# A change to a kernel

A Trainium2 kernel in raw Bass. Each change is traced through the code before it is run; then its result is given, and at the end why.

## The inputs

The reference program's inputs, by name, type and shape:

~~~text
L0_attn_x: float32 [4, 1024, 128]
L0_attn_slope_rate: float32 [8, 1, 1]
L0_attn_qkvu_w: float32 [512, 128]
L0_attn_qkvu_b: float32 [512]
L0_attn_out_w: float32 [128, 128]
L0_attn_out_b: float32 [128]
L0_attn_theta: float32 [8, 1, 16]
L0_ffn_wqkv: float32 [2, 128, 1536]
L0_ffn_q_scale: float32 [2, 64]
L0_ffn_k_scale: float32 [2, 64]
L0_ffn_wo: float32 [2, 512, 128]
L0_ffn_ln_g: float32 [2, 128]
L0_ffn_ln_b: float32 [2, 128]
L0_ffn_w1: float32 [2, 128, 682]
L0_ffn_b1: float32 [2, 682]
L0_ffn_w2: float32 [2, 341, 128]
L0_ffn_b2: float32 [2, 128]
L1_attn_wave_w: float32 [16, 128]
L1_attn_wave_b: float32 [16]
L1_attn_kernel_w: float32 [512, 128]
L1_attn_kernel_b: float32 [512]
L1_attn_out_w: float32 [128, 128]
L1_ffn_gate_w: float32 [128, 8]
L1_ffn_gate_b: float32 [8]
L1_ffn_w1: float32 [8, 128, 128]
L1_ffn_b1: float32 [8, 128]
L1_ffn_w2: float32 [8, 128, 128]
L1_ffn_b2: float32 [8, 128]
L1_ffn_w3: float32 [8, 128, 128]
L1_ffn_b3: float32 [8, 128]
~~~

## The kernel

This version passes the check below. Parts that the changes do not touch are left out, as marked.

~~~python
import math
from contextlib import ExitStack
import concourse.bass as bass
from concourse import mybir
F32 = mybir.dt.float32
BF16 = mybir.dt.bfloat16
I32 = mybir.dt.int32
U32 = mybir.dt.uint32
ALU = mybir.AluOpType
ACT = mybir.ActivationFunctionType
AXX = mybir.AxisListType.X
P = 128
B, N, D = 4, 1024, 128
T = N // P
BLK = 512
J = N // BLK
TB = BLK // P
LN_EPS = 1e-5
H, HD = 8, 16
G = 2
RMS_EPS = 1e-6
TWO_PI_HI, TWO_PI_MID, TWO_PI_LO = 6.28125, 0.0019350051879882812, 3.0199159819e-07
PI_IN = 3.1415925
ROUND = 12582912.0
LAYERS, HB, DH, WIN = 2, 8, 64, 64
INNER = HB * DH
PAIRS = HB // 2
HID = int(D * 4 * 2 / 3)
FB = -(-HID // P)
FW = [min(P, HID - P * i) for i in range(FB)]
HALF = P // 2
MASKED = -1e30
S, KS = 33, 64
CW = 2 * H + H * S
SC = 3
NCH = S // SC
CHUNKS = T * NCH
BCH = TB * NCH
GB = 5
LAG = 2
AHEAD_CHUNKS = 9
HALF_TABLE = 2 * NCH - 1
E_ = 8
EARLY = B - 1
def ap3(tensor_ap, dims):
    return bass.AP(tensor=tensor_ap.tensor, offset=tensor_ap.offset, ap=[tensor_ap.ap[0]] + [list(d) for d in dims])
def plan(steps):
    where, nxt, turns = {}, {}, {}
    for part_, b, what, *a in steps:
        for key, pool in KEYS[part_][what](*a):
            i = nxt.get(pool, 0)
            bank = pool[i % len(pool)]
            nxt[pool] = i + 1
            where[(b, *key)] = (bank, turns.get(bank, 0))
            turns[bank] = turns.get(bank, 0) + 1
    return where, turns
PROJ, SCORE, TURN, CB = ("pa", "pb"), ("sc",), ("ta", "tb"), ("c0", "c1")
PERIOD = 29.0
OPENING, LATE_OPENING, TAIL_AT = 7.0, 4.0, 22.0
SECOND_LAYER = 9.0
AT = {
# ... lines 62 to 65 left out
DENSE = (0.5, 0.59, 0.8)
HEAD_AT, GATHER_AT, GATHER_END = 20.8, 22.8, 44.0
NEXT_AT, NEXT_GATHER, NEXT_END = 17.3, 18.98, 20.78
SUM_LAG = 0.4
NORMS = (0, 1, 2, 3, 4, 6, 5, 7)
def norm_steps(m):
    return [("mean", m), ("var", m)]
def feed_forward_steps(l, j):
    return norm_steps(2 + 2 * l + j) + [("ff", l, j, f) for f in range(FB)] + [("down", l, j)]
def opening_steps():
    steps = [("zero",), ("xT",)] + [("kq", i) for i in range(2 * J * G)] + [("vu",), ("kt",), ("u",), ("KV",), ("E", 0), ("E", 1), ("heads", 0), ("E", 2), ("heads", 1)]
    steps += [("square", 0), ("E", 3), ("heads", 2), ("rms", 0), ("heads", 3), ("y", 0), ("square", 1), ("ao", 0), ("rms", 1), ("mean", 0), ("y", 1), ("var", 0), ("ao", 1)]
    return steps + [("mean", 1), ("shift", 0, 0), ("var", 1), ("shift", 0, 1)]
# ... lines 79 to 81 left out
    for i, step in enumerate(opening):
# ... lines 83 to 88 left out
        for what, phase in at.items():
# ... lines 90 to 106 left out
    for i, step in enumerate(steps[:HEAD]):
        out.append((NEXT_AT + (NEXT_GATHER - NEXT_AT) * i / HEAD, step))
    for i, step in enumerate(late):
# ... lines 110 to 119 left out
def schedule(e):
    out = []
    for b in range(B):
        out += [(PERIOD * b + time, ("first", b, *step)) for time, step in first_times(e)]
        out += [(PERIOD * b + time, ("second", b, *step)) for time, step in second_times() if b < B - 1 or time < TAIL_AT]
    return [step for _, step in sorted(out, key=lambda x: x[0])] + tail_steps()
def when(what, *a):
    if what == "w":
        return NCH * (a[0] - 1) + NCH // 2
    return BCH * (a[0] + 1) - 1 if what in ("cT", "co") else a[0]
def second_head(j):
    return [("x2t", j)] + [("wk", t) for t in range(TB * j, TB * (j + 1))] + [("pos", j)]
def second_steps():
    steps = second_head(0) + [("w", 0)]
    for n in range(CHUNKS + LAG):
        if n < CHUNKS:
            steps.append(("g", n))
            if n % NCH == NCH // 2 and n // NCH + 1 < T:
                steps.append(("w", n // NCH + 1))
        if n >= LAG:
            steps.append(("acc", n - LAG))
            if (n - LAG + 1) % BCH == 0:
                j = (n - LAG) // BCH
                steps += [("cT", j), ("co", j)]
        if n == HALF_TABLE - GB:
            steps += second_head(1)
    return steps
HEAD = 2 + TB + 1
CLEAR = 12
QE = E_ * EARLY * J
QL = QE + E_
QA = QL + E_
def expert_part(q):
    if q < QE:
        e, k = divmod(q, EARLY * J)
        return e, k // J, k % J
    return (q - QE) % E_, EARLY, (q - QE) // E_
def gating_steps(m):
    return [("x3T", m, j) for j in range(J)] + [("lg", m, j) for j in range(J)] + [("soft", m), ("rank", m), ("iT", m)]
def moe_steps(q0, q1, stages):
    out = []
    for q in range(q0, q1 + len(stages) - 1):
        for lag, what in enumerate(stages):
            if q0 <= q - lag < q1:
                out.append((what, q - lag))
    return out
def merge(main, side):
    out, done = [], 0
    for i, step in enumerate(main):
        out.append(step)
        while done < len(side) and (done + 1) * len(main) <= (i + 1) * len(side):
            out.append(side[done])
            done += 1
    return out + side[done:]
def tail_steps():
    late = second_head(1)
    done = {step for time, step in second_times() if time < TAIL_AT}
    second = [("second", B - 1, *x) for x in late + [x for x in second_steps() if x not in late] if x not in done]
    beside = [s for m in range(EARLY) for s in gating_steps(m)] + moe_steps(0, QE, ("h1", "h2", "y", "vs"))
    beside += [("x3T", EARLY, 0), ("lg", EARLY, 0)] + moe_steps(QE, QL, ("h1", "h2", "y"))
    last = moe_steps(QL, QA, ("h1", "h2", "y"))
    behind = [("x3T", EARLY, 1), ("lg", EARLY, 1)] + last[:3] + [("soft", EARLY), ("rank", EARLY)] + last[3:]
    behind += [("vs", q) for q in range(QE, QA)] + [("iT", EARLY)]
    h = len([x for x in late if x not in done])
    k = len(second) - CLEAR
    return second[:h] + merge(second[h:k], [("moe", B, *x) for x in beside]) + second[k:] + [("moe", B, *x) for x in behind]
FIRST_KEYS = {
    "xT": lambda: [(("xT", j), PROJ) for j in range(J)],
    "kq": lambda i: [(("kq", i), PROJ)],
    "zero": lambda: [],
    "vu": lambda: [(("vu", j), PROJ) for j in range(J)],
    "u": lambda: [(("u", j), PROJ) for j in range(J)],
# ... lines 192 to 214 left out
SECOND_KEYS = {
# ... lines 216 to 219 left out
    "co": lambda j: [(("co", j), ("c1",))],
}
MOE_BANKS = ("pa", "pb", "ta", "tb")
FINAL = ("c0", "c1", "pa", "pb", "ta", "tb", "c0", "c1")
MOE_KEYS = {
    "soft": lambda m: [(("pT", m), MOE_BANKS)],
    "rank": lambda m: [],
    "iT": lambda m: [(("iT", m, j), MOE_BANKS) for j in range(J)],
    **{k: (lambda k: lambda *i: [((k, *i), MOE_BANKS)])(k) for k in ("x3T", "lg", "h1", "h2", "y")},
    "vs": lambda q: [],
}
KEYS = {"first": FIRST_KEYS, "second": SECOND_KEYS, "moe": MOE_KEYS}
def build(nc, A):
    where, turns = plan(schedule("pe"))
    with ExitStack() as ctx:
        def sb(name, shape, dt=F32):
            return ctx.enter_context(nc.sbuf_tensor(name, shape, dt))
        psum = {n: ctx.enter_context(nc.psum_tensor(n, [P, BLK], F32)) for n in ("pa", "pb", "ta", "tb", "c0", "c1")}
        psum["sc"] = ctx.enter_context(nc.psum_tensor("sc", [P, 2, BLK], F32))
# ... lines 239 to 269 left out
        def col(i, rows=P):
            return cols[0:rows, i:i + 1]
# ... lines 272 to 279 left out
        keyT = sb("keyT", [P, 2, 2, PAIRS, HALF])
# ... lines 281 to 283 left out
        SIZE_A, SIZE_C = 11264, 9632
# ... lines 285 to 287 left out
        def part(which, *shape):
            n = 1
            for s in shape:
                n *= s
            at = used[which]
            used[which] = at + n
            v = (pool_c if which == "c" else pool_a)[:, at:at + n]
            if len(shape) == 1:
                return v
            names = " ".join(f"d{i}" for i in range(len(shape)))
            return v.rearrange(f"p ({names}) -> p {names}", **{f"d{i}": s for i, s in enumerate(shape)})
# ... lines 299 to 305 left out
        KV = part("a", T, D)
# ... lines 307 to 316 left out
        PT = part("b", 2, PAIRS, 2, P)
        otok = part("b", INNER)
        oT = part("b", 4, BLK)
        h2 = part("b", BLK)
# ... lines 321 to 343 left out
        x3 = x2tok
# ... lines 345 to 347 left out
        prT, wt = (gates[:, k].rearrange("p m (t e) -> p m t e", t=T) for k in (2, 3))
        fin = pool_c[:, 0:B * N].rearrange("p (t d) -> p t d", d=D)
# ... lines 350 to 352 left out
        frs, fnb, ftmp = few[:, 8:10, :], few[:, 10, :], few[:, 11, :]
        x3T = pool_a[:, 5 * N:9 * N].rearrange("p (m n) -> p m n", m=B)
# ... lines 355 to 360 left out
        vm = vmix.rearrange("p a h d -> p (a h d)")
        def ys(q):
            if QE <= q < QL:
                return ys8[:, q - QE, :]
            return csy[:, (q - QL) % 4, :] if q >= QL + 4 else ys4[:, (q - QL if q >= QL else q) % 4, :]
        def indT(m, at, n):
            return (vm[0:E_] if m == EARLY else wq[0:E_, N * m:N * (m + 1)])[:, at:at + n]
        mw = rot.rearrange("p l t a w c -> p l (t a w c)").rearrange("p l (e i d) -> p (l e) i d", i=4, d=D)
        rk1 = lnc[:, 0, :].rearrange("p (t e f) -> p t e f", t=T, e=E_)
        rk2 = lnc[:, 1, :].rearrange("p (t e f) -> p t e f", t=T, e=E_)
        def lgS(m):
            return (x1, xb)[m % 2][0:E_, 1:1 + N]
        vacc = sb("vacc", [P, E_])
        v8 = sb("v8", [E_, D])
        assert max(used["a"], used["b"]) <= SIZE_A and used["c"] <= SIZE_C, used
        posr = pool_c[:, 0:N]
        ang = pool_c[:, N:3 * N].rearrange("p (g n) -> p g n", g=G)
        kk = pool_c[:, 3 * N:5 * N].rearrange("p (g n) -> p g n", g=G)
        rbase = pool_c[:, 5 * N:7 * N].rearrange("p (t c) -> p t c", t=T)
        qkscale = pool_c[:, 7 * N:7 * N + 512].rearrange("p (l c) -> p l c", l=LAYERS)
        tri = pool_c[:, 8 * N:8 * N + P]
        table = nc.dram_tensor("rows_of_x2", (N + 1, 2 * D), F32, kind="Internal").ap()
        x3_dram = nc.dram_tensor("x3_of_all", (B * N, D), F32, kind="Internal").ap()
        PER = {
            "x_loaded": 16, "a_rot": 8, "a_scan": 16, "a_state": 2, "a_zero": 1, "a_att": 1, "a_square": 2, "a_rstd": 2, "a_y": 3,
            "a_ln_square": 2, "a_ln_rstd": 2, "a_ln_out": 2, "ln_square": 6, "ln_rstd": 6, "ln_out": 6,
            "b_shift": 8, "b_square": 32, "b_ss": 32, "b_rn": 32, "b_cos": 16, "b_sin": 32, "b_qk": 16,
            "b_max": 16, "b_recip": 16, "b_mix0": 256, "b_mix1": 256, "b_newton": 48, "c_newton": 8, "f_shift": 9, "f_edge": 1, "f_hn": 4, "f_res": 2,
            "c_silu": 2, "c_act": 4, "c_pos": 26, "c_w": T, "c_table0": 48, "c_table1": 48, "c_prod": CHUNKS, "c_acc": CHUNKS - J,
            **{f"c_gather{i}": 16 * SC * -(-(CHUNKS - i) // GB) for i in range(GB)},
            "c_z": 2, "c_bn": 16, "c_rstd": 4, "c_x3": 8, "c_saved0": 16, "c_saved1": 16,
        }
        SEM = {n: ctx.enter_context(nc.semaphore(n)) for n in PER}
        MOE = {n: ctx.enter_context(nc.semaphore(f"d_{n}")) for n in ("x3", "max", "exp", "rank", "relu", "experts", "sum")}
        filled = {n: ctx.enter_context(nc.semaphore(f"{n}_filled")) for n in psum}
        drained = {n: ctx.enter_context(nc.semaphore(f"{n}_drained")) for n in psum}
        loaded0 = ctx.enter_context(nc.semaphore("first_weights_loaded"))
        loaded = ctx.enter_context(nc.semaphore("weights_loaded"))
        setup = {n: ctx.enter_context(nc.semaphore(f"setup_{n}")) for n in ("dve", "act", "pool", "ready")}
        last = {n: ctx.enter_context(nc.semaphore(f"final_{n}")) for n in ("filled", "vacc", "turned", "v8", "bn", "rstd", "newton", "out_a", "out_v", "stored")}
        def reach(eng, sem, value):
            if not isinstance(value, int) or value > 0:
                eng.wait_ge(sem, value)
                if not isinstance(value, int) and eng in (nc.gpsimd, nc.sync):
                    apart(eng)
        def apart(eng):
            eng.nop(nofuse=True)
        def norm(name, m):
            return ("a_" if m < 2 else "") + "ln_" + name, NORMS.index(m) - (0 if m < 2 else 2)
        def wait_norm(eng, name, m, b):
            sem, n = norm(name, m)
            wait(eng, sem, b, n + 1)
        def wait(eng, name, b, n):
            reach(eng, SEM[name], b * PER[name] + n)
        def wait_filled(eng, key, b):
            if b < 0:
                return
            bank, n = where[(b, *key)]
            reach(eng, filled[bank], n + 1)
            return psum[bank]
        def wait_drained(eng, key, b):
            if b >= 0:
                bank, n = where[(b, *key)]
                reach(eng, drained[bank], n + 1)
        def wait_free(eng, key, b):
            bank, n = where[(b, *key)]
            reach(eng, drained[bank], n)
            return psum[bank]
        def full(key, b):
            return filled[where[(b, *key)][0]]
        def empty(key, b):
            return drained[where[(b, *key)][0]]
        def moe_filled(eng, *key):
            return wait_filled(eng, key, B)
        def moe_drained(eng, *key):
            wait_drained(eng, key, B)
        def moe_free(eng, *key):
            return wait_free(eng, key, B)
        def moe_full(*key):
            return full(key, B)
        def moe_empty(*key):
            return empty(key, B)
        def run(eng, first, second, moe, order="pe"):
            for part_, b, *s in schedule(order):
                if part_ == "first":
                    first(b, *s)
                elif part_ == "second":
                    second(b, *s)
                else:
                    moe(*s)
        def chunk_added(eng, b, n):
            if n % BCH == BCH - 1:
                wait_filled(eng, ("sum", n // BCH), b)
            else:
                wait(eng, "c_acc", b, n + 1 - n // BCH)
        def attention_half(eng, b, j):
            if j:
                return wait_filled(eng, ("att",), b)[:, j, :]
            wait(eng, "a_att", b, 1)
            return psum["sc"][:, 0, :]
        def gel(l, j, f):
            return (lnc, lnq)[f % 2][:, (2 + 2 * l + j) % 2, :]
# ... lines 463 to 465 left out
        def at_start(b):
            return isinstance(b, int) and b == 0
        block = ctx.enter_context(nc.Block())
        @block.sync
        def _(sp):
            sp.wait_ge(setup["ready"], 1)
            def first(b, what, *a):
                if what == "xT" and not at_start(b):
                    wait(sp, "a_y", b - 1, 3)
                    sp.dma_start(xtok[:], A["batch"](A["x"], b)).then_inc(SEM["x_loaded"], 16)
                elif what == "v":
                    l, n = a
                    wait_drained(sp, ("vp", l, n), b)
                    i = T * l + n
                    for rows, at in ((slice(0, HALF), i % 3), (slice(HALF, P), (i + 1) % 3)):
                        sp.dma_start(vmix[rows, at], vring[rows, n % 2]).then_inc(SEM[f"b_mix{n % 2}"], 16)
            def second(b, what, *a):
                if what == "x2t":
                    j, = a
                    wait_drained(sp, ("x2t", j), b)
                    wait(sp, "c_prod", b, 0)
                    landed, half = SEM[f"c_table{j}"], x2tok[:, TB * j:TB * (j + 1), :]
                    rows = table[:, D:2 * D]
                    sp.dma_start(table[1 + BLK * j:1 + BLK * (j + 1), 0:D].rearrange("(t p) d -> p t d", p=P), half).then_inc(landed, 16)
                    sp.dma_start(rows[BLK * j:BLK * (j + 1)].rearrange("(t p) d -> p t d", p=P), half).then_inc(landed, 16)
                    if j == 0:
                        sp.dma_start(table[0:1, 0:D], x2tok[0:1, 0, :]).then_inc(landed, 16)
                    else:
                        sp.dma_start(rows[N:N + 1], x2tok[P - 1:P, T - 1, :]).then_inc(landed, 16)
                elif what == "co":
                    j, = a
                    wait(sp, "c_x3", b, TB * (j + 1))
                    sp.dma_start(A["batch"](A["flat"](x3_dram), b)[:, TB * j:TB * (j + 1), :], x3[:, TB * j:TB * (j + 1), :]).then_inc(SEM[f"c_saved{j}"], 16)
            def load_x3(m):
                for j in range(J):
                    sp.wait_ge(SEM[f"c_saved{j}"], 16 * (m + 1))
                if m:
                    moe_filled(sp, "x3T", m - 1, J - 1)
                else:
                    wait(sp, "a_y", B - 1, 3)
                sp.dma_start(xtok[:], A["batch"](x3_dram, m)).then_inc(MOE["x3"], 16)
            def moe(what, *a):
                if what == "x3T" and a == (0, 0):
                    load_x3(0)
                    wait(sp, "b_qk", B - 1, LAYERS * T)
                    for e in range(E_):
                        sp.dma_start(mw[:, e, 0:3, :], A["experts"][e]).then_inc(MOE["experts"], 16)
                        sp.dma_start(mw[:, e, 3, :], A["everywhere"](A["b3"], D * e, D)).then_inc(MOE["experts"], 16)
                elif what == "x3T" and a[1] == J - 1 and a[0] + 1 < EARLY:
                    load_x3(a[0] + 1)
            for dst, src in weight_loads[:n_first]:
                sp.dma_start(dst, src).then_inc(loaded0, 16)
            sp.dma_start(xtok[:], A["batch"](A["x"], 0)).then_inc(SEM["x_loaded"], 16)
            for dst, src in weight_loads[n_first:]:
                sp.dma_start(dst, src).then_inc(loaded, 16)
            run(sp, first, second, moe)
            for i in range(B * J):
                sp.wait_ge(last["out_v" if i % 2 else "out_a"], TB * (i // 2 + 1))
                sp.dma_start(A["outv"](i), fin[:, TB * i:TB * (i + 1), :]).then_inc(last["stored"], 16)
            for j in range(J):
                sp.wait_ge(SEM[f"c_saved{j}"], 16 * B)
            sp.wait_ge(last["stored"], 16 * B * J)
        @block.gpsimd
        def _(pool):
            pool.sem_inc(setup["ready"], 1)
            nc.gpsimd.memset(x1[:, 0:1], 0.0)
            nc.gpsimd.memset(xb[:, 0:1], 0.0)
            nc.gpsimd.memset(xm[:, 0:1], 0.0)
            nc.gpsimd.memset(keyT[:], 0.0)
            nc.gpsimd.memset(none[:], 0.0)
            nc.gpsimd.memset(vmix[:], 0.0)
            nc.gpsimd.memset(vacc[:], 0.0)
            nc.gpsimd.memset(meanw[:], 1.0 / D).then_inc(setup["pool"], 1)
            pool.wait_ge(setup["pool"], 1)
            def first(b, what, *a):
                if what == "zero":
                    wait_filled(pool, ("O", LAYERS - 1, T - 1), b - 1)
                    nc.gpsimd.memset(vp[:], 0.0).then_inc(SEM["a_zero"], 1)
            def gather(b, n):
                if n == 0:
                    wait(pool, "c_table0", b, 48)
                if n % BCH == 0:
                    wait(pool, "c_pos", b, 13 * (n // BCH + 1))
                if n == HALF_TABLE:
                    wait(pool, "c_table1", b, 48)
                if n >= GB:
                    chunk_added(pool, b, n - GB)
                else:
                    chunk_added(pool, b - 1, CHUNKS - 1 - (CHUNKS - 1 - n) % GB)
                t, c = divmod(n, NCH)
                for s in range(SC):
                    pool.indirect_dma_start(
                        gat[:, n % GB, s, :], None, table,
                        bass.IndirectOffsetOnAxis(ap=idx[:, t, SC * c + s:SC * c + s + 1], axis=0),
                    ).then_inc(SEM[f"c_gather{n % GB}"], 16)
            def second(b, what, *a):
                if what == "pos" and a[0] == 0:
                    for n in range(GB - 1):
                        gather(b, n)
                elif what == "w":
                    t, = a
                    wait(pool, "c_pos", b, 13 * (t // TB + 1))
                    wait(pool, "c_prod", b - (t < 2), NCH * (t - 1 + (T if t < 2 else 0)))
                    for c in range(2):
                        ins = nc.gpsimd.tensor_tensor(
                            wlh[:, t % 2, :, c, :], ap3(wk[:, t, 2 * H:], [[1, S], [S, H]]),
                            ap3(frac[:, S * t:, c], [[2, S], [0, H]]), ALU.mult)
                    ins.then_inc(SEM["c_w"], 1)
                elif what == "g":
                    n = a[0] + GB - 1
                    if n < CHUNKS:
                        gather(b, n)
            def moe(what, *a):
                pass
            run(pool, first, second, moe)
        @block.scalar
        def _(act):
            act.wait_ge(setup["ready"], 1)
            act.wait_ge(loaded0, 16 * n_first)
            def angles():
                act.wait_ge(setup["dve"], 8)
                for g in range(G):
                    nc.scalar.activation(csT[:, g, :], ang[:, g, :], ACT.Sin).then_inc(setup["act"], 1)
            def decays():
                act.wait_ge(loaded, 16 * n_loads)
                for h in range(H):
                    nc.scalar.activation(emask[:, h % 4, h // 4, :], tri, ACT.Exp, scale=slope[:, h:h + 1])
                nc.scalar.activation(es[:], slope_c[:], ACT.Exp).then_inc(setup["act"], 1)
            def log_exp():
                nc.scalar.preload_act_table_set("natural_log_exp_and_others")
            def copy_out(key, dst, b, view=None):
                src = wait_filled(act, key, b)
                nc.scalar.copy(dst, src[:, :] if view is None else view(src)).then_inc(empty(key, b), 1)
            def tiles(n):
                return lambda s: s[:, :].rearrange("p (a b) -> p a b", a=n)
# ... lines 601 to 723 left out
            def moe(what, *a):
# ... lines 725 to 728 left out
                elif what == "lg":
                    m, j = a
                    src = moe_filled(act, "lg", m, j)
                    if j == 0 and m >= 2:
                        moe_filled(act, "pT", m - 2)
                    nc.scalar.activation(lgS(m)[:, BLK * j:BLK * (j + 1)], src[0:E_, :], ACT.Identity, bias=gb[:]).then_inc(moe_empty("lg", m, j), 1)
                elif what == "soft":
                    m, = a
                    act.wait_ge(MOE["max"], 3 * m + 1)
                    nc.scalar.activation(lgS(m), lgS(m), ACT.Exp, bias=lgs[:, m, 0:1], accum_out=lgs[:, m, 1:2]).then_inc(MOE["exp"], 1)
                elif what == "iT":
                    m, = a
                    for j in range(J):
                        src = moe_filled(act, "iT", m, j)
                        nc.scalar.copy(indT(m, BLK * j, BLK), src[0:E_, :]).then_inc(moe_empty("iT", m, j), 1)
                elif what == "h1":
                    q, = a
                    src = moe_filled(act, "h1", q)
                    nc.scalar.activation(h1s[:, q % 2, :], src[:, :], ACT.Relu, bias=col(C1 + expert_part(q)[0])).then_inc(moe_empty("h1", q), 1)
                elif what == "h2":
                    q, = a
                    src = moe_filled(act, "h2", q)
                    nc.scalar.activation(h2s[:, q % 2, :], src[:, :], ACT.Relu, bias=col(C2 + expert_part(q)[0])).then_inc(moe_empty("h2", q), 1)
                elif what == "y":
                    q, = a
                    moe_drained(act, "y", q)
                    nc.scalar.activation(ys(q), ys(q), ACT.Relu).then_inc(MOE["relu"], 1)
            def token_rstd(sem, stats, logs, at):
                ts = slice(at, at + TB)
                stats()
                nc.scalar.activation(rst[:, 0, ts], mv[:, ts, 1], ACT.Ln, bias=col(EPS)).then_inc(sem, 1)
                logs()
                nc.scalar.activation(rst[:, 1, ts], rst[:, 0, ts], ACT.Exp, scale=-0.5).then_inc(sem, 1)
            run(act, first, second, moe, "act")
            for g in range(B):
                ts = slice(T * g, T * (g + 1))
                act.wait_ge(last["bn"], 2 * T * (g + 1))
                nc.scalar.activation(frs[:, 0, ts], fmv[:, ts, 1], ACT.Ln, bias=col(EPS)).then_inc(last["rstd"], 1)
                act.wait_ge(last["rstd"], 2 * g + 1)
                nc.scalar.activation(frs[:, 1, ts], frs[:, 0, ts], ACT.Exp, scale=-0.5).then_inc(last["rstd"], 1)
                act.wait_ge(last["newton"], 5 * (g + 1))
                for t in range(TB):
                    i = T * g + t
                    nc.scalar.activation(fin[:, i, :], psum[FINAL[2 * g]][:, P * t:P * (t + 1)], ACT.Identity, bias=fnb[:, i:i + 1],
                                         scale=frs[:, 1, i:i + 1]).then_inc(last["out_a"], 1)
        @block.vector
        def _(dve):
            V = nc.vector
            dve.wait_ge(setup["ready"], 1)
            dve.wait_ge(loaded0, 16 * n_first)
            for g in range(G):
                V.tensor_scalar(ang[:, g, :], posr, col(TH + g), None, ALU.mult)
            V.tensor_copy(identb[:], ident[:]).then_inc(setup["dve"], 1)
# ... lines 782 to 790 left out
            dve.wait_ge(setup["dve"], 7)
            V.tensor_scalar(ang[:, :, :], ang[:, :, :], -PI_IN, None, ALU.max).then_inc(setup["dve"], 1)
            def shift(dst, src, j, sem):
                V.tensor_copy(dst[0:64], src[0:64, 1 + BLK * j:1 + BLK * (j + 1)]).then_inc(SEM[sem], 1)
                V.tensor_copy(dst[64:P], src[64:P, BLK * j:BLK * (j + 1)]).then_inc(SEM[sem], 1)
            def block_of(x, j):
                return x[:, 1 + BLK * j:1 + BLK * (j + 1)]
            def polish(r, x, t, sem, done):
                V.scalar_tensor_tensor(t, x, -0.5, r, ALU.mult, ALU.mult).then_inc(sem, 1)
                done(1)
                V.tensor_tensor(t, t, r, ALU.mult).then_inc(sem, 1)
                done(2)
                V.scalar_tensor_tensor(r, t, 1.5, r, ALU.add, ALU.mult).then_inc(sem, 1)
                done(3)
# ... lines 805 to 966 left out
            def normalize(b, l, t):
                i = T * l + t
                wait(dve, "b_rn", b, 2 * i + 2)
                polish(ssq[:, t % 2, 1, :], ssq[:, t % 2, 0, :], newt[:, 0:16], SEM["b_newton"], lambda k: wait(dve, "b_newton", b, 3 * i + k))
                for w, key in enumerate((("qp", l, t), ("kp", l, t))):
                    src = wait_filled(dve, key, b)
                    V.tensor_tensor(qn[:, w], src[:, :].rearrange("p (h d) -> p h d", h=HB),
                                    ap3(ssq[:, t % 2, 1, HB * w:HB * (w + 1)], [[1, HB], [0, DH]]), ALU.mult).then_inc(empty(key, b), 1)
# ... lines 975 to 988 left out
            def token_polish(at, sem, done):
                ts = slice(at, at + TB)
                V.tensor_scalar(rst[:, 0, ts], mv[:, ts, 1], LN_EPS, None, ALU.add).then_inc(sem, 1)
                done(1)
                polish(rst[:, 1, ts], rst[:, 0, ts], newt[:, 0:TB], sem, lambda k: done(1 + k))
            def second(b, what, *a):
# ... lines 995 to 1010 left out
                elif what == "co":
# ... lines 1012 to 1024 left out
                    for t in range(TB * j, TB * (j + 1)):
                        V.tensor_scalar(x3[:, t, :], zc[:, t % TB, :], mv[:, t, 0:1], rst[:, 1, t:t + 1], ALU.subtract, ALU.mult).then_inc(SEM["c_x3"], 1)
            def moe(what, *a):
                if what == "soft":
                    m, = a
                    moe_drained(dve, "lg", m, J - 1)
                    V.tensor_reduce(lgs[:, m, 0:1], lgS(m), AXX, ALU.max, negate=True).then_inc(MOE["max"], 1)
                    dve.wait_ge(MOE["exp"], m + 1)
                    V.reciprocal(lgs[:, m, 2:3], lgs[:, m, 1:2]).then_inc(MOE["max"], 1)
                    dve.wait_ge(MOE["max"], 3 * m + 2)
                    V.tensor_scalar(lgS(m), lgS(m), lgs[:, m, 2:3], None, ALU.mult).then_inc(MOE["max"], 1)
                    src = moe_filled(dve, "pT", m)
                    V.tensor_copy(prT[:, m], src[:, 0:T * E_].rearrange("p (t e) -> p t e", t=T)).then_inc(moe_empty("pT", m), 1)
                elif what == "rank":
                    ranks(*a)
                elif what == "y":
                    q, = a
                    src = moe_filled(dve, "y", q)
                    V.tensor_tensor(ys(q).rearrange("p (t c) -> p t c", t=TB), src[:, :].rearrange("p (t c) -> p t c", t=TB),
                                    ap3(mw[:, expert_part(q)[0], 3, :], [[0, TB], [1, D]]), ALU.add).then_inc(moe_empty("y", q), 1)
            def positions(b, j):
                ts = slice(TB * j, TB * (j + 1))
                p4, l4, f4 = pos[:, ts], lo[:, ts], frac.rearrange("p (t s) c -> p t s c", t=T)[:, ts]
                wait(dve, "c_act", b, 2 * (j + 1))
                wait(dve, "c_w", b - 1, TB * (j + 1))
                def step(i, ins):
                    ins.then_inc(SEM["c_pos"], 1)
                    wait(dve, "c_pos", b, 13 * j + i)
                def spread(k):
                    return ap3(fp[:, k, ts], [[1, TB], [0, S]])
                step(1, V.tensor_reduce(fp[:, 0, ts], sgt[:, 0, ts], AXX, ALU.add))
                step(2, V.tensor_reduce(fp[:, 1, ts], sgt[:, 1, ts], AXX, ALU.add))
                step(3, V.tensor_scalar(fp[:, 2, ts], fp[:, 0, ts], 15.0 / H, 1.0, ALU.mult, ALU.add))
                step(4, V.scalar_tensor_tensor(fp[:, 3, ts], fp[:, 1, ts], 16.0 / H, base[:, ts], ALU.mult, ALU.add))
                step(5, V.tensor_tensor(p4, ap3(sidx[:], [[0, TB], [1, S]]), spread(2), ALU.mult))
                step(6, V.tensor_tensor(p4, p4, spread(3), ALU.add))
                step(7, V.tensor_scalar(p4, p4, 0.0, N - 1.0, ALU.max, ALU.min))
                step(8, V.tensor_scalar(l4, p4, ROUND, ROUND, ALU.add, ALU.subtract))
                step(9, V.tensor_tensor(f4[:, :, :, 0], l4, p4, ALU.is_gt))
                step(10, V.tensor_tensor(l4, l4, f4[:, :, :, 0], ALU.subtract))
                step(11, V.tensor_tensor(f4[:, :, :, 1], p4, l4, ALU.subtract))
                step(12, V.tensor_scalar(f4[:, :, :, 0], f4[:, :, :, 1], -1.0, 1.0, ALU.mult, ALU.add))
                wait(dve, f"c_gather{(BCH * (j + 1) - 1) % GB}", b - 1, 16 * SC * ((BCH * (j + 1) - 1) // GB + 1))
                V.tensor_scalar(idx[:, ts], l4, 1.0, None, ALU.add).then_inc(SEM["c_pos"], 1)
            def ranks(m):
                other = ap3(prT[:, m], [[E_, T], [0, E_], [1, E_]])
                own = ap3(prT[:, m], [[E_, T], [1, E_], [0, E_]])
                moe_drained(dve, "pT", m)
                def step(i, ins):
                    ins.then_inc(MOE["rank"], 1)
                    dve.wait_ge(MOE["rank"], 7 * m + i)
                step(1, V.tensor_tensor(rk1, other, own, ALU.is_gt))
                step(2, V.tensor_tensor(rk2, other, own, ALU.is_equal))
                step(3, V.tensor_tensor(rk2, rk2, ap3(ties[:], [[0, T], [E_, E_], [1, E_]]), ALU.mult))
                step(4, V.tensor_tensor(rk1, rk1, rk2, ALU.add))
                step(5, V.tensor_reduce(cnt[:, m], rk1.rearrange("p t e f -> p (t e) f"), AXX, ALU.add))
                step(6, V.tensor_scalar(ind[:, m], cnt[:, m], 1.5, None, ALU.is_lt))
                V.tensor_tensor(wt[:, m], ind[:, m].rearrange("p (t e) -> p t e", t=T), prT[:, m], ALU.mult).then_inc(MOE["rank"], 1)
            run(dve, first, second, moe, "dve")
            dve.wait_ge(MOE["sum"], 1)
            V.tensor_copy(vacc[:], psum["sc"][:, 0, 0:E_]).then_inc(last["vacc"], 1)
            dve.wait_ge(last["turned"], 1)
            V.tensor_copy(v8[:], psum["sc"][0:E_, 1, 0:D]).then_inc(last["v8"], 1)
            def final_bank(i):
                return psum[FINAL[i // TB]][:, P * (i % TB):P * (i % TB + 1)]
            def final_stats(g):
                dve.wait_ge(last["filled"], g + 1)
                for i in range(T * g, T * (g + 1)):
                    V.bn_stats(fbn[:, i, :], final_bank(i)).then_inc(last["bn"], 1)
                dve.wait_ge(last["bn"], 2 * T * g + T)
                for i in range(T * g, T * (g + 1)):
                    V.bn_aggr(fmv[:, i, :], fbn[:, i, :]).then_inc(last["bn"], 1)
            def final_norm(g):
                ts = slice(T * g, T * (g + 1))
                dve.wait_ge(last["rstd"], 2 * g + 2)
                V.tensor_scalar(frs[:, 0, ts], fmv[:, ts, 1], LN_EPS, None, ALU.add).then_inc(last["newton"], 1)
                dve.wait_ge(last["newton"], 5 * g + 1)
                polish(frs[:, 1, ts], frs[:, 0, ts], ftmp[:, ts], last["newton"], lambda k: dve.wait_ge(last["newton"], 5 * g + 1 + k))
                V.scalar_tensor_tensor(fnb[:, ts], fmv[:, ts, 0], -1.0, frs[:, 1, ts], ALU.mult, ALU.mult).then_inc(last["newton"], 1)
                for i in range(T * g + TB, T * (g + 1)):
                    V.tensor_scalar(fin[:, i, :], final_bank(i), fmv[:, i, 0:1], frs[:, 1, i:i + 1], ALU.subtract, ALU.mult).then_inc(last["out_v"], 1)
            for g in range(B):
                final_stats(g)
                if g:
                    final_norm(g - 1)
            final_norm(B - 1)
        @block.tensor
        def _(pe):
            pe.wait_ge(setup["ready"], 1)
# ... lines 1114 to 1116 left out
            PE = nc.tensor
            mm = PE.matmul
            def turn_tiles(out, src, n=TB):
                for i in range(n):
                    ins = PE.transpose(out[:, P * i:P * (i + 1)], src(i), ident[:])
                return ins
            def first(b, what, *a):
# ... lines 1124 to 1128 left out
                elif what == "kq":
# ... lines 1130 to 1134 left out
                    out = wait_free(pe, ("kq", i), b)
                    mm(out[:, :], wkq[:, w, P * g:P * (g + 1)], xin[:, BLK * j:BLK * (j + 1)], start=True, stop=True).then_inc(full(("kq", i), b), 1)
                elif what == "vu":
                    if at_start(b):
# ... lines 1139 to 1294 left out
            def block_of(x, j):
                return x[:, 1 + BLK * j:1 + BLK * (j + 1)]
# ... lines 1297 to 1341 left out
            def moe(what, *a):
# ... lines 1343 to 1349 left out
                    turn_tiles(out, lambda i: (xtok if m < EARLY else x3)[:, TB * j + i, :]).then_inc(moe_full("x3T", m, j), 1)
                elif what == "lg":
# ... lines 1352 to 1354 left out
                    out = moe_free(pe, "lg", m, j)
                    mm(out[0:E_, :], gw[:], x3T[:, m, BLK * j:BLK * (j + 1)], start=True, stop=True).then_inc(moe_full("lg", m, j), 1)
                elif what == "soft":
                    m, = a
                    pe.wait_ge(MOE["max"], 3 * m + 3)
                    out = moe_free(pe, "pT", m)
                    apart(pe)
# ... lines 1362 to 1364 left out
                elif what == "iT":
                    m, = a
                    pe.wait_ge(MOE["rank"], 7 * (m + 1))
                    for j in range(J):
                        out = moe_free(pe, "iT", m, j)
                        for i in range(TB):
                            t = TB * j + i
                            ins = PE.transpose(out[0:E_, P * i:P * (i + 1)], ind[:, m, E_ * t:E_ * (t + 1)], ident[:])
                        ins.then_inc(moe_full("iT", m, j), 1)
                elif what in ("h1", "h2", "y", "vs"):
                    expert(what, *a)
            def expert(what, q):
                e, m, j = expert_part(q)
                if what == "h1":
                    if q == 0:
                        pe.wait_ge(MOE["experts"], 32 * E_)
                elif what == "h2":
                    moe_drained(pe, "h1", q)
# ... lines 1383 to 1385 left out
                    apart(pe)
                else:
                    if q == 0:
                        pe.wait_ge(drained["sc"], turns["sc"])
                    pe.wait_ge(MOE["rank"], 7 * (m + 1))
                    pe.wait_ge(MOE["relu"], q + 1)
                if what == "vs":
                    for i in range(TB):
                        ins = mm(psum["sc"][:, 0, e:e + 1], ys(q)[:, P * i:P * (i + 1)], wt[:, m, TB * j + i, e:e + 1],
                                 start=(q == 0 and i == 0), stop=(q == QA - 1 and i == TB - 1), skip_group_check=True)
                    if q == QA - 1:
                        ins.then_inc(MOE["sum"], 1)
                    return
                out = moe_free(pe, what, q)
                if what == "h1":
                    ins = mm(out[:, :], mw[:, e, 0, :], x3T[:, m, BLK * j:BLK * (j + 1)], start=True, stop=True)
                elif what == "h2":
                    ins = mm(out[:, :], mw[:, e, 1, :], h1s[:, q % 2, :], start=True, stop=True)
                else:
                    for i in range(TB):
                        ins = mm(out[:, P * i:P * (i + 1)], h2s[:, q % 2, P * i:P * (i + 1)], mw[:, e, 2, :], start=True, stop=True)
                ins.then_inc(moe_full(what, q), 1)
            run(pe, first, second, moe)
            def final_tiles(g):
                return [(psum[FINAL[2 * g + j]][:, P * i:P * (i + 1)], BLK * j + P * i) for j in range(J) for i in range(TB)]
            def final_rows(g):
                for out, at in final_tiles(g):
                    PE.matmul(out, x3T[:, g, at:at + P], ident[:], start=(at % BLK == 0), stop=False, is_transpose=True, skip_group_check=True)
            def final_sums(g):
                for out, at in final_tiles(g):
                    ins = mm(out, indT(g, at, P), v8[:], start=False, stop=(at % BLK == BLK - P), skip_group_check=True)
                ins.then_inc(last["filled"], 1)
            for c in CB:
                pe.wait_ge(drained[c], turns[c])
            for bank in MOE_BANKS:
                pe.wait_ge(drained[bank], turns[bank])
            final_rows(0)
            pe.wait_ge(last["vacc"], 1)
            PE.transpose(psum["sc"][0:E_, 1, 0:D], vacc[:], ident[:]).then_inc(last["turned"], 1)
            final_rows(1)
            final_rows(2)
            pe.wait_ge(last["v8"], 1)
            for g in range(B):
                if g == B - 1:
                    pe.wait_ge(last["out_a"], TB)
                    pe.wait_ge(last["out_v"], TB)
                    final_rows(g)
                final_sums(g)
def kernel(**inputs):
    import numpy as np
    import concourse.bacc as _bacc
    from concourse.bass_utils import run_bass_kernel_spmd as _run
    f = lambda n: np.ascontiguousarray(np.asarray(inputs[n]))
    c = np.ascontiguousarray
    rows = np.array([(4 * g + r) * HD + d for g in range(G) for r in range(4) for _ in range(2) for d in range(HD)])
# ... lines 1441 to 1450 left out
    def pad(a, n, axis):
        width = [(0, 0)] * a.ndim
        width[axis] = (0, n - a.shape[axis])
        return np.pad(a, width)
# ... lines 1455 to 1468 left out
    phase = np.tile(np.repeat(np.array([np.pi / 2, 0.0], np.float32), HD), 4).reshape(P, 1)
    ones = np.ones((P, 1), np.float32)
# ... lines 1471 to 1487 left out
    sc = bs[None, :] ** power[:, None]
    sc = np.concatenate([sc, sc], -1)
# ... lines 1490 to 1508 left out
    for name, a in host.items():
        arrays[f"in_{name}"] = a
        dram[name] = nc.dram_tensor(f"in_{name}", a.shape, mybir.dt.from_np(a.dtype), kind="ExternalInput").ap()
    out = nc.dram_tensor("out", (B, N, D), F32, kind="ExternalOutput").ap()
    def everywhere(row, n):
        return bass.AP(tensor=row.tensor, offset=row.offset, ap=[[0, P], [1, n]])
# ... lines 1515 to 1528 left out
    def batch_of(t, b):
        rows_ = t[b * N:(b + 1) * N] if isinstance(b, int) else t[bass.ds(b * N, N)]
        return rows_.rearrange("(t p) d -> p t d", p=P)
    A = {"x": dram["x"].rearrange("b n d -> (b n) d"), "loads": loads, "batch": batch_of, "flat": lambda t: t,
# ... lines 1533 to 1539 left out
~~~

## The check

Each version is built for the chip and then run in the instruction-level simulator with its race detector on. The run must end, and the outputs must be finite and agree with the reference within bounds. A version can fail by a data race, a semaphore race, a deadlock, NaN or inf, wrong values, a read of memory that it has not written, or a refusal by the build. The simulator fills memory that was never written with NaN and refuses most reads of bytes that still belong to an earlier tile.

## Change 1, to the kernel above

~~~diff
--- before.py
+++ after.py
@@ -145,6 +145,7 @@
             steps += second_head(1)
     return steps
 HEAD = 2 + TB + 1
+OUT_A = 6
 CLEAR = 12
 QE = E_ * EARLY * J
 QL = QE + E_
@@ -177,9 +178,9 @@
     second = [("second", B - 1, *x) for x in late + [x for x in second_steps() if x not in late] if x not in done]
     beside = [s for m in range(EARLY) for s in gating_steps(m)] + moe_steps(0, QE, ("h1", "h2", "y", "vs"))
     beside += [("x3T", EARLY, 0), ("lg", EARLY, 0)] + moe_steps(QE, QL, ("h1", "h2", "y"))
-    last = moe_steps(QL, QA, ("h1", "h2", "y"))
-    behind = [("x3T", EARLY, 1), ("lg", EARLY, 1)] + last[:3] + [("soft", EARLY), ("rank", EARLY)] + last[3:]
-    behind += [("vs", q) for q in range(QE, QA)] + [("iT", EARLY)]
+    last = moe_steps(QL, QA, ("h1", "h2", "y", "ws"))
+    behind = [("x3T", EARLY, 1), ("lg", EARLY, 1)] + last[:3] + [("soft", EARLY), ("rank", EARLY)]
+    behind += merge(last[3:], [("wa", i) for i in range(TB)] + [("iT", EARLY)])
     h = len([x for x in late if x not in done])
     k = len(second) - CLEAR
     return second[:h] + merge(second[h:k], [("moe", B, *x) for x in beside]) + second[k:] + [("moe", B, *x) for x in behind]
@@ -226,7 +227,7 @@
     "rank": lambda m: [],
     "iT": lambda m: [(("iT", m, j), MOE_BANKS) for j in range(J)],
     **{k: (lambda k: lambda *i: [((k, *i), MOE_BANKS)])(k) for k in ("x3T", "lg", "h1", "h2", "y")},
-    "vs": lambda q: [],
+    "vs": lambda q: [], "ws": lambda q: [], "wa": lambda i: [],
 }
 KEYS = {"first": FIRST_KEYS, "second": SECOND_KEYS, "moe": MOE_KEYS}
 def build(nc, A):
@@ -371,6 +372,8 @@
         def lgS(m):
             return (x1, xb)[m % 2][0:E_, 1:1 + N]
         vacc = sb("vacc", [P, E_])
+        ones = sb("ones", [P, 1])
+        wsum = keyT.rearrange("p a b c d -> p (a b c d)").rearrange("p (e d) -> p e d", e=E_)
         v8 = sb("v8", [E_, D])
         assert max(used["a"], used["b"]) <= SIZE_A and used["c"] <= SIZE_C, used
         posr = pool_c[:, 0:N]
@@ -391,7 +394,7 @@
             "c_z": 2, "c_bn": 16, "c_rstd": 4, "c_x3": 8, "c_saved0": 16, "c_saved1": 16,
         }
         SEM = {n: ctx.enter_context(nc.semaphore(n)) for n in PER}
-        MOE = {n: ctx.enter_context(nc.semaphore(f"d_{n}")) for n in ("x3", "max", "exp", "rank", "relu", "experts", "sum")}
+        MOE = {n: ctx.enter_context(nc.semaphore(f"d_{n}")) for n in ("x3", "max", "exp", "rank", "relu", "experts", "weighted", "sum")}
         filled = {n: ctx.enter_context(nc.semaphore(f"{n}_filled")) for n in psum}
         drained = {n: ctx.enter_context(nc.semaphore(f"{n}_drained")) for n in psum}
         loaded0 = ctx.enter_context(nc.semaphore("first_weights_loaded"))
@@ -520,7 +523,10 @@
                 sp.dma_start(dst, src).then_inc(loaded, 16)
             run(sp, first, second, moe)
             for i in range(B * J):
-                sp.wait_ge(last["out_v" if i % 2 else "out_a"], TB * (i // 2 + 1))
+                g, j = divmod(i, J)
+                sp.wait_ge(last["out_a"], OUT_A * g + (OUT_A if j else TB))
+                if j:
+                    sp.wait_ge(last["out_v"], (T - OUT_A) * (g + 1))
                 sp.dma_start(A["outv"](i), fin[:, TB * i:TB * (i + 1), :]).then_inc(last["stored"], 16)
             for j in range(J):
                 sp.wait_ge(SEM[f"c_saved{j}"], 16 * B)
@@ -535,6 +541,7 @@
             nc.gpsimd.memset(none[:], 0.0)
             nc.gpsimd.memset(vmix[:], 0.0)
             nc.gpsimd.memset(vacc[:], 0.0)
+            nc.gpsimd.memset(ones[:], 1.0)
             nc.gpsimd.memset(meanw[:], 1.0 / D).then_inc(setup["pool"], 1)
             pool.wait_ge(setup["pool"], 1)
             def first(b, what, *a):
@@ -767,9 +774,9 @@
                 act.wait_ge(last["rstd"], 2 * g + 1)
                 nc.scalar.activation(frs[:, 1, ts], frs[:, 0, ts], ACT.Exp, scale=-0.5).then_inc(last["rstd"], 1)
                 act.wait_ge(last["newton"], 5 * (g + 1))
-                for t in range(TB):
+                for t in range(OUT_A):
                     i = T * g + t
-                    nc.scalar.activation(fin[:, i, :], psum[FINAL[2 * g]][:, P * t:P * (t + 1)], ACT.Identity, bias=fnb[:, i:i + 1],
+                    nc.scalar.activation(fin[:, i, :], psum[FINAL[i // TB]][:, P * (t % TB):P * (t % TB + 1)], ACT.Identity, bias=fnb[:, i:i + 1],
                                          scale=frs[:, 1, i:i + 1]).then_inc(last["out_a"], 1)
         @block.vector
         def _(dve):
@@ -1037,11 +1044,32 @@
                     V.tensor_copy(prT[:, m], src[:, 0:T * E_].rearrange("p (t e) -> p t e", t=T)).then_inc(moe_empty("pT", m), 1)
                 elif what == "rank":
                     ranks(*a)
+                elif what == "wa":
+                    i, = a
+                    dve.wait_ge(MOE["rank"], 7 * B)
+                    dve.wait_ge(MOE["relu"], QL)
+                    for e in range(E_):
+                        weigh(E_ * i + e, QE + e, i, E_ * (i - 1) + e)
+                elif what == "ws":
+                    q, = a
+                    dve.wait_ge(MOE["relu"], q + 1)
+                    for i in range(TB):
+                        n = E_ * TB + TB * (q - QL) + i
+                        weigh(n, q, i, n - 1 if i else E_ * (TB - 1) + q - QL)
                 elif what == "y":
                     q, = a
                     src = moe_filled(dve, "y", q)
                     V.tensor_tensor(ys(q).rearrange("p (t c) -> p t c", t=TB), src[:, :].rearrange("p (t c) -> p t c", t=TB),
                                     ap3(mw[:, expert_part(q)[0], 3, :], [[0, TB], [1, D]]), ALU.add).then_inc(moe_empty("y", q), 1)
+            def weigh(n, q, i, last_of):
+                e, m, j = expert_part(q)
+                y, w = ys(q)[:, P * i:P * (i + 1)], wt[:, m, TB * j + i, e:e + 1]
+                if last_of < 0:
+                    ins = V.tensor_scalar(wsum[:, e, :], y, w, None, ALU.mult)
+                else:
+                    dve.wait_ge(MOE["weighted"], last_of + 1)
+                    ins = V.scalar_tensor_tensor(wsum[:, e, :], y, w, wsum[:, e, :], ALU.mult, ALU.add)
+                ins.then_inc(MOE["weighted"], 1)
             def positions(b, j):
                 ts = slice(TB * j, TB * (j + 1))
                 p4, l4, f4 = pos[:, ts], lo[:, ts], frac.rearrange("p (t s) c -> p t s c", t=T)[:, ts]
@@ -1101,7 +1129,7 @@
                 dve.wait_ge(last["newton"], 5 * g + 1)
                 polish(frs[:, 1, ts], frs[:, 0, ts], ftmp[:, ts], last["newton"], lambda k: dve.wait_ge(last["newton"], 5 * g + 1 + k))
                 V.scalar_tensor_tensor(fnb[:, ts], fmv[:, ts, 0], -1.0, frs[:, 1, ts], ALU.mult, ALU.mult).then_inc(last["newton"], 1)
-                for i in range(T * g + TB, T * (g + 1)):
+                for i in range(T * g + OUT_A, T * (g + 1)):
                     V.tensor_scalar(fin[:, i, :], final_bank(i), fmv[:, i, 0:1], frs[:, 1, i:i + 1], ALU.subtract, ALU.mult).then_inc(last["out_v"], 1)
             for g in range(B):
                 final_stats(g)
@@ -1392,9 +1420,7 @@
                 if what == "vs":
                     for i in range(TB):
                         ins = mm(psum["sc"][:, 0, e:e + 1], ys(q)[:, P * i:P * (i + 1)], wt[:, m, TB * j + i, e:e + 1],
-                                 start=(q == 0 and i == 0), stop=(q == QA - 1 and i == TB - 1), skip_group_check=True)
-                    if q == QA - 1:
-                        ins.then_inc(MOE["sum"], 1)
+                                 start=(q == 0 and i == 0), stop=False, skip_group_check=True)
                     return
                 out = moe_free(pe, what, q)
                 if what == "h1":
@@ -1419,16 +1445,19 @@
                 pe.wait_ge(drained[c], turns[c])
             for bank in MOE_BANKS:
                 pe.wait_ge(drained[bank], turns[bank])
-            final_rows(0)
+            for g in range(B - 1):
+                final_rows(g)
+            for e in range(E_):
+                pe.wait_ge(MOE["weighted"], E_ * TB + TB * (e + 1))
+                ins = mm(psum["sc"][:, 0, e:e + 1], wsum[:, e, :], ones[:], start=False, stop=(e == E_ - 1), skip_group_check=True)
+            ins.then_inc(MOE["sum"], 1)
             pe.wait_ge(last["vacc"], 1)
             PE.transpose(psum["sc"][0:E_, 1, 0:D], vacc[:], ident[:]).then_inc(last["turned"], 1)
-            final_rows(1)
-            final_rows(2)
             pe.wait_ge(last["v8"], 1)
             for g in range(B):
                 if g == B - 1:
-                    pe.wait_ge(last["out_a"], TB)
-                    pe.wait_ge(last["out_v"], TB)
+                    pe.wait_ge(last["out_a"], OUT_A)
+                    pe.wait_ge(last["out_v"], T - OUT_A)
                     final_rows(g)
                 final_sums(g)
 def kernel(**inputs):
~~~

### Trace

1. Hunks in order.
 - `OUT_A = 6` is a new constant.
 - `tail_steps`: `last` gains stage "ws"; `behind` loses "vs" for q in QE..QA-1 and merges `last[3:]` with four "wa" steps and "iT".
 - `MOE_KEYS`: "ws" and "wa" have no banks.
 - New SBUF `ones` [P,1]; `wsum` is a view of `keyT`.
 - New semaphore `MOE["weighted"]`.
 - sync: output stores wait on `out_a` and `out_v` with new counts.
 - gpsimd: a memset of `ones`.
 - scalar: six final tiles per batch instead of four.
 - vector: "wa", "ws" and `weigh`; the final loop starts at `T * g + OUT_A`.
 - tensor: "vs" no longer stops or increments `sum`; `final_rows(0..2)` move ahead; eight matmuls of `wsum` by `ones` enter bank `sc`; waits before `final_rows(3)` change.

2. Constants: EARLY=3, J=2, E_=8, so QE=48, QL=56, QA=64; TB=4, T=8. `expert_part(48..55)` gives e=q-48, m=3, j=0; `expert_part(56..63)` gives e=q-56, m=3, j=1. `keyT` holds 2*2*4*64 = 1024 floats per partition, and `wsum` needs 8*128 = 1024. The shapes agree.

3. Does `wsum` overwrite a `keyT` still in use? "wa" waits `MOE["relu"] >= 56`. Each relu follows `moe_drained(act, "y", q)`, hence the vector add, hence the tensor engine's y matmuls. The last of those, for y 55, are issued after batch 3's second part except for its CLEAR steps, which concern gathers and output, and matmuls complete in program order (the Trainium skill's TensorE page). The key reads of attention lie earlier. The exact `keyT` readers are in left-out lines; nothing printed shows a conflict.

4. Is `ones` written before use? The memset is on gpsimd before the memset that increments `setup["pool"]`. The tensor engine's own start waits are in the left-out lines 1114-1116. By the time of the read there are long dependency chains from gpsimd through gathers and `c_w`. `ones` is four bytes per partition, so no space sum is needed.

5. Operand legality of `weigh`: `tensor_scalar` and `scalar_tensor_tensor` take SBUF fp32 tensors and a [P,1] pointer scalar `wt[:, m, TB*j+i, e:e+1]`. Everything starts at partition 0. This is legal. The closure name `weigh` is defined after `moe`, but before `run(dve, ...)`, so it resolves.

6. Increment numbering of `weighted`. "wa" i, expert e uses n = 8i+e, so i=0 gives 0..7, i=1 gives 8..15, i=3 gives 24..31. "ws" q uses n = 32+4(q-56)+i, so q=56 gives 32..35 and q=63 gives 60..63. The numbers assume that all 32 "wa" products come before the first "ws". Does the schedule do so?

7. `moe_steps(56, 64, ("h1","h2","y","ws"))` walks q=56..66:
 - q=56: h1 56.
 - q=57: h1 57, h2 56.
 - q=58: h1 58, h2 57, y 56.
 - q=59: h1 59, h2 58, y 57, ws 56.
 - The last trips: q=64 gives h2 63, y 62, ws 61; q=65 gives y 63, ws 62; q=66 gives ws 63.
 
 The total is 32 steps; `last[:3]` is h1 56, h1 57, h2 56, leaving 29.

8. `merge(last[3:], side)` has len(main)=29 and len(side)=5. A side item goes out when `(done + 1) * 29 <= (i + 1) * 5`:
 - done=0: 29 <= 5(i+1), first at i+1=6.
 - done=1: 58, at i+1=12.
 - done=2: 87, at i+1=18.
 - done=3: 116, at i+1=24.
 - done=4: 145, at i+1=29 ("iT").
 
 Main items 1..7 are h1 58, h2 57, y 56, h1 59, h2 58, y 57, ws 56. So wa 0 comes after item 6, ws 56 is next, and wa 1 comes only after item 12 (h1 61).

9. Vector at wa 0: `dve.wait_ge(MOE["rank"], 7 * B)` needs 28; `ranks(3)` has already been issued on the same engine and reaches 28. Relu 56 needs q up to 55, whose adds came earlier. For e=0..7 `last_of` is -8..-1, negative, so no chain wait. `weighted` reaches 8.

10. Vector at ws 56: `dve.wait_ge(MOE["relu"], 57)` is met, since y 56 was added at item 3 and scalar relus it. Then i=0: `last_of = E_ * (TB - 1) + q - QL` = 24, so `dve.wait_ge(MOE["weighted"], last_of + 1)` waits for 25. The value is 8. Who raises it? Only `ins.then_inc(MOE["weighted"], 1)` in `weigh`, which runs only from "wa" and "ws" on the vector engine. The missing 17 increments belong to wa 1, wa 2 and wa 3 (wa 3's first product makes 25), all behind this wait in the same stream. Could a different order apply to the vector engine? `schedule(e)` ends with `+ tail_steps()`, which takes no engine argument, and `run` calls the steps in list order. The vector engine stops for good.

11. Consequences: y 58 is never added, so scalar waits in `moe_drained(act, "y", 58)`. The tensor engine runs out of drained banks or stays at its `weighted` and `drained` waits. The sync engine never sees `out_a` and the run cannot end.

12. Remaining places. Output counts: six on scalar and two on vector per batch; store j=0 waits `out_a` 6g+4, store j=1 waits 6(g+1) and `out_v` 2(g+1); consistent. Scalar reads `FINAL[i // TB]`, where tiles 4 and 5 of a batch share a bank with vector's tiles 6 and 7. In batch g the scalar copies and `final_norm(g)` may overlap: both start from newton 5(g+1), vector straight after its own increment. Scalar does four tiles of the other bank first while vector does two, with no semaphore between the two engines. The Trainium skill's PSUM page says reads by two engines of one bank and quadrant collide. This is a possible fault, but it lies after the stop at step 10. Vector's `final_stats(g+1)` uses other banks.

13. Accumulation in `sc`: `start` only on q=0, i=0, which clears the bank's bits, so the first later matmul into each of columns 1..7 overwrites and the rest add. The wait `E_*TB + TB*(e+1)` is 36 for e=0 and 64 for e=7, which fits the numbering. `ones` gives sums over partitions, the intended result.

14. Weighing: the self-wait in step 10 is certain on every schedule and comes before the final-phase bank overlap of step 12, which is only possible and is never reached. The forecast is a hang: the vector engine at ws 56 waits for `weighted` >= 25 with 8 counted, and its own later steps hold the rest.

Verdict before the run: it deadlocks (chance of passing: 2 in 100).

### Result

The version deadlocked.

~~~text
DeadlockException: Deadlock detected!
simulate(): machine quiescent with 26 timeline(s) still parked — deadlock:
  core 0 I-11714: parked on SemWait { wait: SyncWait { sync_type: semaphore, id: 157, ant_name: Some("d_weighted"), wait_mode: sem_ge_imm, wait_value: Some(25), wait_reg: None }, receive_overhead_ns: 7 }
  core 0 I-22467: parked on SemWait { wait: SyncWait { sync_type: semaphore, id: 167, ant_name: Some("pb_drained"), wait_mode: sem_ge_imm, wait_value: Some(306), wait_reg: None }, receive_overhead_ns: 29 }
  core 0 I-22626: parked on SemWait { wait: SyncWait { sync_type: semaphore, id: 96, ant_name: Some("barrier_Pool_Activation_PE_DVE_SP_gather"), wait_mode: sem_ge_imm, wait_value: Some(4), wait_reg: None }, receive_overhead_ns: 8 }
  core 0 I-365: parked on SemWait { wait: SyncWait { sync_type: semaphore, id: 186, ant_name: Some("final_out_a"), wait_mode: sem_ge_imm, wait_value: Some(4), wait_reg: None }, receive_overhead_ns: 0 }
  core 0 I-7242: parked on SemWait { wait: SyncWait { sync_type: semaphore, id: 167, ant_name: Some("pb_drained"), wait_mode: sem_ge_imm, wait_value: Some(306), wait_reg: None }, receive_overhead_ns: 8 }
[cut]
~~~

## Trying a fix

Step 10 found it: the `d_weighted` wait for 25 is `ws` 56 with count 8, ahead of its remaining "wa" steps. All four must precede item 7. Step 12's bank overlap also gets a wait, on `out_v`. The printed message is cut.

~~~diff
--- before.py
+++ after.py
@@ -181,5 +181,5 @@
     last = moe_steps(QL, QA, ("h1", "h2", "y", "ws"))
     behind = [("x3T", EARLY, 1), ("lg", EARLY, 1)] + last[:3] + [("soft", EARLY), ("rank", EARLY)]
-    behind += merge(last[3:], [("wa", i) for i in range(TB)] + [("iT", EARLY)])
+    behind += merge(last[3:9], [("wa", i) for i in range(TB)]) + last[9:] + [("iT", EARLY)]
     h = len([x for x in late if x not in done])
     k = len(second) - CLEAR
@@ -776,4 +776,6 @@
                 act.wait_ge(last["newton"], 5 * (g + 1))
                 for t in range(OUT_A):
+                    if t == TB:
+                        act.wait_ge(last["out_v"], (T - OUT_A) * (g + 1))
                     i = T * g + t
                     nc.scalar.activation(fin[:, i, :], psum[FINAL[i // TB]][:, P * (t % TB):P * (t % TB + 1)], ACT.Identity, bias=fnb[:, i:i + 1],
~~~

Merging four "wa" steps into six main items places them after items 2, 3, 5 and 6, so `weighted` reaches 32 before `ws` 56 waits for 25. "iT" keeps its place. The new `out_v` wait needs only vector's `final_norm(g)`, which never waits for `out_a` of the same batch. The remaining risks are left-out readers of `keyT`, the tensor engine's start waits for `ones`, and rounding from the new order of sums. Chance of passing: 85 in 100.

The patched version passed the check.

The run confirms that the end is reached and the outputs agree; the patched version was not run on a chip. The patch cures the fault and keeps the change's `merge` and `OUT_A = 6`. Scalar's last two tiles of each batch no longer overlap vector's two, and no run tested that added wait alone. "All four must precede item 7" holds only while "ws" 56 stays item 7: moving "ws" later would also do.

## Why change 1 failed

The rule comes from the code and the message: a wait whose remaining increments are issued later on the same engine never ends. A chip would hang too, since each engine has one instruction stream; not run there. Before the change, "vs" on the tensor engine waited on `MOE["rank"]` and `MOE["relu"]`, raised by other engines, and it waited for no count that a later "vs" step had to raise.

The trace in hindsight. The forecast before the run was right. Step 10 decided it, resting on the placement worked out in step 8; both hold.

Step 3 rested partly on left-out `keyT` readers and step 4 on the tensor engine's left-out start waits. The run of change 1 stopped before the read of `ones`. It did pass "wa" 0, the first writes of `wsum`, and its printed message names no race there, but it did not reach the writes of the later steps. The patched version ran through those lines, and the check reported no fault in them.

Step 12's possible bank overlap (scalar on tiles 4 and 5, vector on 6 and 7 of one bank) was not reached in that run. The patched version orders the two by a wait on `out_v`, so its pass does not tell whether the check would have objected to the overlap. The rule on two engines in one bank and quadrant, reads included, is that of the Trainium skill's PSUM page.

To carry over. When schedule steps are interleaved and their waits use fixed counts that the same engine raises, write out the merged order and confirm, for each such wait, that enough increments to reach its count are issued before it.
